# A change to a kernel

A Trainium2 kernel in raw Bass. Each change is traced through the code before it is run; then its result is given, and at the end why.

## The inputs

The reference program's inputs, by name, type and shape:

~~~text
L0_attn_a_x: float32 [8, 256, 256]
L0_attn_a_q_a_w: float32 [192, 256]
L0_attn_a_q_b_w: float32 [2048, 192]
L0_attn_a_kv_a_w: float32 [128, 256]
L0_attn_a_kv_b_w: float32 [3072, 64]
L0_attn_a_o_w: float32 [256, 2048]
L0_attn_b_wq: float32 [256, 16, 128]
L0_attn_b_wk: float32 [256, 16, 128]
L0_attn_b_wv: float32 [256, 16, 128]
L0_attn_b_wo: float32 [16, 128, 256]
L0_ffn_Wg: float32 [8, 256, 256]
L0_ffn_Wu: float32 [8, 256, 256]
L0_ffn_Wd: float32 [8, 256, 256]
L0_ffn_Wr: float32 [256, 8]
L0_ffn_temperature: float32 [1]
~~~

## The kernel

This version passes the check below. Parts that the changes do not touch are left out, as marked.

~~~python
from contextlib import ExitStack
import concourse.bass as bass
from concourse import mybir
import numpy as np
ALU = mybir.AluOpType
ACT = mybir.ActivationFunctionType
AX = mybir.AxisListType.X
F32 = mybir.dt.float32
F32R = mybir.dt.float32r
P = 128
B, T, D = 8, 256, 256
N = B * T
NT = N // P
KD = D // P
G = 512
NG = N // G
TG = G // P
BG = G // T
H = 16
HP = H // 2
# ... lines 21 to 34 left out
def norm_signals(nc, ctx, c, name):
    sem = lambda n: ctx.enter_context(nc.semaphore(f"{name}_{n}"))
    v = Core()
    v.moments, v.meanvar, v.shifted, v.rstd, v.normed = c.moments, c.meanvar, c.shifted, c.rstd, c.normed
    v.stats_done, v.var_done, v.rstd_done = sem("stats_done"), sem("var_done"), sem("rstd_done")
    v.normed_done, v.turned, v.hi_done, v.lo_done = sem("normed_done"), sem("turned"), sem("hi_done"), sem("lo_done")
    return v
def norm_stats(nc, c, v, dve, s):
    for i in range(TG):
        nc.vector.bn_stats(v.moments[:, i, :], c.x[:, s * TG + i, :]).then_inc(v.stats_done, 1)
    dve.wait_ge(v.stats_done, (2 * s + 1) * TG)
    for i in range(TG):
        nc.vector.bn_aggr(v.meanvar[:, s % 2, i, :], v.moments[:, i, :]).then_inc(v.stats_done, 1)
    dve.wait_ge(v.stats_done, (2 * s + 2) * TG)
    nc.vector.tensor_scalar(v.shifted[:, s % 2], v.meanvar[:, s % 2, :, 1], EPS, None, ALU.add).then_inc(v.var_done, 1)
# ... lines 50 to 56 left out
        ins = nc.vector.tensor_scalar(v.normed[:, i, :], c.x[:, s * TG + i, :], v.meanvar[:, s % 2, i, 0:1], v.rstd[:, s % 2, i:i + 1], ALU.subtract, ALU.mult)
# ... lines 58 to 74 left out
def matmul3(nc, out, left, right, start, stop):
    (lh, ll), (rh, rl) = left, right
    nc.tensor.matmul(out, ll, rh, start=start, stop=False)
    nc.tensor.matmul(out, lh, rl, start=False, stop=False)
    return nc.tensor.matmul(out, lh, rh, start=False, stop=stop)
def opening(nc, c, name, a, x, const, small, temperature, order, weights, stage, stage_in):
    with ExitStack() as ctx:
        sem = lambda n: ctx.enter_context(nc.semaphore(f"{name}_{n}"))
        sb = lambda n, s, d=F32: ctx.enter_context(nc.sbuf_tensor(f"{name}_{n}", s, d))
        small_in = sb("small_in", [P, KD, S_COLS])
        swapped = sb("swapped", [P, 2, G])
        x_in = [sem(f"x_in_{s}") for s in range(NG)]
        const_in, small_read, others_in, small_hi, small_lo = sem("const_in"), sem("small_read"), sem("others_in"), sem("small_hi"), sem("small_lo")
        half_set, wr_zero = sem("half_set"), sem("wr_zero")
        q1_ready, q2_ready, keys_ready = sem("q1_ready"), sem("q2_ready"), sem("keys_ready")
        q1_hi, q1_lo, q2_hi, q2_lo = sem("q1_hi"), sem("q1_lo"), sem("q2_hi"), sem("q2_lo")
        rope_read, swap_done, sin_done, rotated = sem("rope_read"), sem("swap_done"), sem("sin_done"), sem("rotated")
        keys_hi, keys_lo, turned, values_done = sem("keys_hi"), sem("keys_lo"), sem("turned"), sem("values_done")
        fold_ready, fold_hi = sem("fold_ready"), sem("fold_hi")
# ... lines 94 to 96 left out
        TURNED = lambda s: c.ps[:, 6 + s % 2, 0:TG * KVR]
        slot = lambda s: slice(s * G, (s + 1) * G)
        block = ctx.enter_context(nc.Block())
        @block.sync
        def _(sp):
            tiles = lambda s: slice(s * TG, (s + 1) * TG)
# ... lines 103 to 113 left out
        def _(pe):
# ... lines 115 to 118 left out
            def project(s, parts):
# ... lines 120 to 122 left out
                for m, out, read, count, ready in ((0, Q1, q1_lo, s, q1_ready), (1, Q2, q2_lo, s, q2_ready), (2, KEYS(s), swap_done, s - 1, keys_ready))[parts]:
                    after(pe, read, count)
                    col = slice(m * P, (m + 1) * P)
# ... lines 126 to 128 left out
            def turn_keys(s):
                pe.wait_ge(rope_read, s + 1)
                after(pe, values_done, s - 1)
                for i in range(TG):
                    t = s * TG + i
# ... lines 134 to 136 left out
            project(0, slice(0, 2))
            turn_rows(1)
            project(0, slice(2, 3))
            for s in range(1, NG):
                if s + 1 < NG:
                    turn_rows(s + 1)
                project(s, slice(0, 3))
# ... lines 144 to 146 left out
            for h, bank in ((0, Q1), (1, Q2)):
                fold_product(nc, bank, stage, h).then_inc(fold_ready, 1)
            turn_keys(NG - 1)
        @block.scalar
        def _(act):
# ... lines 152 to 156 left out
            def queries(s):
# ... lines 158 to 162 left out
                after(act, rotated, s - 1)
                swap_a(nc, KEYS(s), swapped[:, s % 2, :]).then_inc(swap_done, 1)
            def keys_values(s):
# ... lines 166 to 168 left out
                nc.scalar.copy(a.values[:, s * TG:(s + 1) * TG, :], TURNED(s).rearrange("p (t d) -> p t d", d=KVR)).then_inc(values_done, 1)
# ... lines 170 to 177 left out
            for h, bank in ((0, Q1), (1, Q2)):
                act.wait_ge(fold_ready, h + 1)
                fold_upper(nc, bank, stage, a.wh, h).then_inc(fold_hi, 1)
            keys_values(NG - 1)
        @block.vector
        def _(dve):
# ... lines 184 to 214 left out
            nc.vector.reciprocal(c.inv_temperature[:], c.temperature[:])
            for h, bank in ((0, Q1), (1, Q2)):
                dve.wait_ge(fold_hi, h + 1)
                fold_lower(nc, bank, stage, a.wh, a.wl, h)
# ... lines 219 to 221 left out
        def _(pool):
            def rotate(s):
                pool.wait_ge(swap_done, s + 1)
                after(pool, keys_lo, s - 1)
# ... lines 226 to 229 left out
                nc.gpsimd.tensor_tensor(a.keys[64:128, slot(s)], a.keys[64:128, slot(s)], swapped[64:128, s % 2, :], ALU.add).then_inc(rotated, 1)
# ... lines 231 to 244 left out
def fold_product(nc, bank, stage, h):
    r = slice(64 * h, 64 * h + 64)
    for m in range(2):
        ins = nc.tensor.matmul(bank[:, m * KVR:(m + 1) * KVR], stage[r, A_PASS + m * P:A_PASS + (m + 1) * P], stage[r, A_K:A_K + KVR], start=True, stop=True)
    return ins
def fold_parts(bank, stage, w, h):
    rot = stage[:, A_ROT:A_ROT + 4 * ROT].rearrange("p (m h d) -> p m h d", m=2, h=2)
    return ((w[:, :, h, 0:KVR], bank[:, 0:2 * KVR].rearrange("p (m d) -> p m d", m=2)), (w[:, :, h, KVR:P], rot[:, :, h]))
def fold_upper(nc, bank, stage, wh, h):
    for upper, source in fold_parts(bank, stage, wh, h):
        ins = nc.scalar.copy(upper, source)
    return ins
def fold_lower(nc, bank, stage, wh, wl, h):
    for (upper, source), (lower, _) in zip(fold_parts(bank, stage, wh, h), fold_parts(bank, stage, wl, h)):
        ins = nc.vector.tensor_tensor(lower, source, upper.bitcast(F32), ALU.subtract)
# ... lines 260 to 263 left out
ALL_ROWS, ROT_ROWS = slice(0, P), slice(64, P)
# ... lines 265 to 274 left out
def times_table(engine, c, out, src, rows, col):
    return engine.tensor_tensor(by_batch(out), by_batch(src), table(c, rows, col), ALU.mult)
def after(engine, semaphore, count):
    if not isinstance(count, int) or count > 0:
        engine.wait_ge(semaphore, count)
PAIRS = 4
def moved(it, s, j, by):
    at = PAIRS * s + j + by
    return it + at // (PAIRS * NG), at // PAIRS % NG, at % PAIRS
def attention_a(nc, c, name, a, weights, stage, stage_in, norm, ahead):
    with ExitStack() as ctx:
        sem = lambda n: ctx.enter_context(nc.semaphore(f"{name}_{n}"))
        sb = lambda n, s, d=F32: ctx.enter_context(nc.sbuf_tensor(f"{name}_{n}", s, d))
        wh, wl = a.wh, a.wl
        woh, wol = sb("woh", [P, D], F32R), sb("wol", [P, D], F32R)
# ... lines 290 to 292 left out
        negmax, total, inv = (sb(n, [P, PAIRS, 2]) for n in ("negmax", "total", "inv"))
        probs = sb("probs", [P, PAIRS, 2, T])
        probsT = sb("probsT", [P, 2, 2, T])
        mh, ml = sb("mh", [P, 2, G], F32R), sb("ml", [P, 2, G], F32R)
        fold_ready, fold_hi, fold_lo = sem("fold_ready"), sem("fold_hi"), sem("fold_lo")
        wo_ready, wo_hi, wo_lo = sem("wo_ready"), sem("wo_hi"), sem("wo_lo")
        proj_ready, rope_read, rotated, q_hi, q_lo = sem("proj_ready"), sem("rope_read"), sem("rotated"), sem("q_hi"), sem("q_lo")
        scores_ready, maxed, exp_done, inv_done, scaled = sem("scores_ready"), sem("maxed"), sem("exp_done"), sem("inv_done"), sem("scaled")
        turned, probsT_done, pv_done, mix_hi, mix_lo = sem("turned"), sem("probsT_done"), sem("pv_done"), sem("mix_hi"), sem("mix_lo")
        out_ready, out_added, swap_done, sin_done = sem("out_ready"), sem("out_added"), sem("swap_done"), sem("sin_done")
        S = lambda j: c.ps[:, j % 2, :]
# ... lines 304 to 306 left out
        OUT = c.ps[:, 7, :]
        folded_out = OUT[:, 0:D]
        LAST = (HP - 1, NG - 1, PAIRS - 1)
        slot_no = lambda it, s: it * NG + s
        pair_no = lambda it, s, j: (it * NG + s) * PAIRS + j
# ... lines 312 to 320 left out
        def _(pe):
            def fold_query(it, h):
                if h == 0:
                    pe.wait_ge(stage_in, 16 * (it + 1))
                after(pe, rope_read, 2 * NG * it + h - 1)
                after(pe, swap_done, 2 * NG * it + h - 1)
                fold_product(nc, PROJ(h), stage, h).then_inc(fold_ready, 1)
            def fold_output(it):
                after(pe, out_added, 2 * NG * it)
                for h in range(2):
                    ins = nc.tensor.matmul(folded_out[64 * h:64 * h + 64], stage[:, A_V + h * KVR:A_V + (h + 1) * KVR], stage[:, A_O + h * D:A_O + (h + 1) * D], start=True, stop=True)
                ins.then_inc(wo_ready, 1)
            def project(it, s, h):
                if s == 0:
                    after(pe, fold_lo, 2 * it + h - 1)
                after(pe, rope_read, 2 * slot_no(it, s) + h - 1)
                after(pe, swap_done, 2 * slot_no(it, s) + h - 1)
                g = slice(s * G, (s + 1) * G)
# ... lines 339 to 344 left out
            def scores(it, s, j):
                g = pair_no(it, s, j)
                h, b = j // 2, j % 2
                if b == 0:
                    pe.wait_ge(q_lo, 2 * slot_no(it, s) + h + 1)
                after(pe, exp_done, g - 1)
                keys = slice(s * G + b * T, s * G + (b + 1) * T)
                for q in range(2):
                    rows = slice(b * T + q * P, b * T + (q + 1) * P)
                    ins = matmul3(nc, S(j)[:, q * T:(q + 1) * T], (qh[:, s % 2, h, rows], ql[:, s % 2, h, rows]), (a.kh[:, keys], a.kl[:, keys]), True, True)
                ins.then_inc(scores_ready, 1)
            def turn(it, s, j):
                g = pair_no(it, s, j)
                pe.wait_ge(scaled, g + 1)
                after(pe, probsT_done, g)
                for q in range(2):
                    for k in range(2):
                        ins = nc.tensor.transpose(TURN[:, k * T + q * P:k * T + (q + 1) * P], probs[:, j, q, k * P:(k + 1) * P], c.ident)
                ins.then_inc(turned, 1)
            def mix(it, s, j):
                g = pair_no(it, s, j)
                h, b = j // 2, j % 2
                pe.wait_ge(probsT_done, g + 1)
                if j == 0:
                    after(pe, mix_lo, slot_no(it, s) - 1)
                for k in range(2):
                    ins = nc.tensor.matmul(MIX(s)[64 * h:64 * h + 64, b * T:(b + 1) * T], a.values[:, s * TG + b * 2 + k, :], probsT[:, j % 2, k, :], start=(k == 0), stop=(k == 1))
                ins.then_inc(pv_done, 1)
            def output(it, s, i, bank=OUT):
                n = slot_no(it, s)
                if i == 0:
                    pe.wait_ge(mix_lo, n + 1)
                    if s == 0:
                        pe.wait_ge(wo_lo, it + 1)
                if bank is OUT:
                    after(pe, out_added, 2 * n + i)
                else:
                    pe.wait_ge(exp_done, PAIRS * NG * HP)
                for t in range(2):
                    tok = slice((2 * i + t) * P, (2 * i + t + 1) * P)
                    ins = matmul3(nc, bank[:, t * D:(t + 1) * D], (mh[:, s % 2, tok], ml[:, s % 2, tok]), (woh[:], wol[:]), True, True)
                ins.then_inc(out_ready, 1)
            def step(it, s, j):
                first, last = it == 0 if isinstance(it, int) else False, it == HP - 1 if isinstance(it, int) else False
# ... lines 389 to 391 left out
                if not (first and s == 0 and j == 0):
                    mix(*moved(it, s, j, -1))
                if j == 0 and not (first and s <= 1):
                    output(*moved(it, s, 0, -2 * PAIRS)[:2], 1)
                if j == 2 and not (first and s == 0):
                    output(*moved(it, s, 0, -PAIRS)[:2], 0)
# ... lines 398 to 423 left out
            output(HP - 1, NG - 2, 1)
            norm_turn(nc, c, norm, pe, 1, norm_banks)
            output(HP - 1, NG - 1, 0, S(0))
            output(HP - 1, NG - 1, 1, S(1))
            norm_turn(nc, c, norm, pe, 2, norm_banks)
        @block.scalar
        def _(act):
# ... lines 431 to 433 left out
            def fold_output(it):
                act.wait_ge(wo_ready, it + 1)
                nc.scalar.copy(woh[:], folded_out).then_inc(wo_hi, 1)
            def swap(it, s, h):
                m = 2 * slot_no(it, s) + h
                act.wait_ge(rope_read, m + 1)
                after(act, rotated, m - 1)
                swap_a(nc, PROJ(h), swapped[:, h, :]).then_inc(swap_done, 1)
            def query_hi(it, s, h):
                n = slot_no(it, s)
                act.wait_ge(rotated, 2 * n + h + 1)
                after(act, scores_ready, PAIRS * (n - 2) + 2 * h + 2)
                nc.scalar.copy(qh[:, s % 2, h, :], raw[:, h, :]).then_inc(q_hi, 1)
            def exps(it, s, j):
                g = pair_no(it, s, j)
                act.wait_ge(maxed, g + 1)
                after(act, turned, g - PAIRS + 1)
                for q in range(2):
                    ins = nc.scalar.activation(probs[:, j, q, :], S(j)[:, q * T:(q + 1) * T], ACT.Exp, bias=negmax[:, j, q:q + 1], accum_out=total[:, j, q:q + 1])
                ins.then_inc(exp_done, 1)
            def take_turned(it, s, j):
                g = pair_no(it, s, j)
                act.wait_ge(turned, g + 1)
                after(act, pv_done, g - 1)
                nc.scalar.copy(probsT[:, j % 2].rearrange("p k t -> p (k t)"), TURN).then_inc(probsT_done, 1)
            def mixed_hi(it, s):
                n = slot_no(it, s)
                act.wait_ge(pv_done, PAIRS * (n + 1))
                after(act, out_ready, 2 * (n - 1))
                nc.scalar.copy(mh[:, s % 2, :], MIX(s)).then_inc(mix_hi, 1)
            def step(it, s, j):
                first, last = it == 0 if isinstance(it, int) else False, it == HP - 1 if isinstance(it, int) else False
# ... lines 466 to 468 left out
                if j == 1 and not (first and s == 0):
# ... lines 470 to 503 left out
        def _(dve):
# ... lines 505 to 507 left out
            def fold_output(it):
                dve.wait_ge(wo_hi, it + 1)
                nc.vector.tensor_tensor(wol[:], folded_out, woh[:].bitcast(F32), ALU.subtract).then_inc(wo_lo, 1)
            def rope(it, s, h):
                m = 2 * slot_no(it, s) + h
                dve.wait_ge(proj_ready, m + 1)
                after(dve, q_lo, m - 1)
                times_table(nc.vector, c, raw[:, h, :], PROJ(h), ALL_ROWS, C_COSA).then_inc(rope_read, 1)
            def row_max(it, s, j):
                dve.wait_ge(scores_ready, pair_no(it, s, j) + 1)
                nc.vector.tensor_reduce(negmax[:, j, :], S(j).rearrange("p (q t) -> p q t", q=2), AX, ALU.max, negate=True).then_inc(maxed, 1)
            def scale(it, s, j):
                g = pair_no(it, s, j)
                dve.wait_ge(exp_done, g + 1)
                nc.vector.reciprocal(inv[:, j, :], total[:, j, :]).then_inc(inv_done, 1)
                dve.wait_ge(inv_done, g + 1)
                for q in range(2):
                    ins = nc.vector.tensor_scalar(probs[:, j, q, :], probs[:, j, q, :], inv[:, j, q:q + 1], None, ALU.mult)
                ins.then_inc(scaled, 1)
            def mixed_lo(it, s):
                n = slot_no(it, s)
                dve.wait_ge(mix_hi, n + 1)
                nc.vector.tensor_tensor(ml[:, s % 2, :], MIX(s), mh[:, s % 2, :].bitcast(F32), ALU.subtract).then_inc(mix_lo, 1)
            def add_out(it, s, i, bank=OUT):
                dve.wait_ge(out_ready, 2 * slot_no(it, s) + i + 1)
                t = s * TG + 2 * i
                nc.vector.tensor_tensor(c.x[:, t:t + 2, :], bank.rearrange("p (t d) -> p t d", d=D), c.x[:, t:t + 2, :], ALU.add).then_inc(out_added, 1)
            def step(it, s, j):
                first, last = it == 0 if isinstance(it, int) else False, it == HP - 1 if isinstance(it, int) else False
                if j == 1 and not (first and s <= 1):
                    add_out(*moved(it, s, 0, -2 * PAIRS)[:2], 1)
                if not (last and s == NG - 1 and j >= 2):
                    row_max(*moved(it, s, j, 2))
                if not (last and s == NG - 1 and j == 3):
                    scale(*moved(it, s, j, 1))
# ... lines 543 to 548 left out
                if j == 3 and not (first and s == 0):
                    add_out(*moved(it, s, 0, -PAIRS)[:2], 0)
                if j == 1 and not (first and s == 0):
# ... lines 552 to 560 left out
            def normalise_stats(s):
                dve.wait_ge(out_added, 2 * slot_no(HP - 1, s) + 2)
# ... lines 563 to 571 left out
            scale(0, 0, 0)
# ... lines 573 to 577 left out
            add_out(HP - 1, NG - 2, 1)
# ... lines 579 to 582 left out
            add_out(HP - 1, NG - 1, 0, S(0))
            add_out(HP - 1, NG - 1, 1, S(1))
# ... lines 585 to 587 left out
        def _(pool):
            def finish_queries(n, s, h):
# ... lines 590 to 594 left out
                nc.gpsimd.tensor_tensor(rows, rows, other, ALU.add).then_inc(rotated, 1)
# ... lines 596 to 604 left out
def attention_b(nc, c, name, w_qkv, w_out, stage, wo_stage, stage_in, wo_in, own_norm, norm, ahead):
    W = T + P
    with ExitStack() as ctx:
        sem = lambda n: ctx.enter_context(nc.semaphore(f"{name}_{n}"))
        sb = lambda n, s, d=F32: ctx.enter_context(nc.sbuf_tensor(f"{name}_{n}", s, d))
        wh, wl = sb("wh", [P, 3, KD, 2 * P], F32R), sb("wl", [P, 3, KD, 2 * P], F32R)
        woh, wol = sb("woh", [P, 2, D], F32R), sb("wol", [P, 2, D], F32R)
# ... lines 612 to 625 stand in the diff
        PROJ = lambda i: c.ps[:, 3 + i % 2, :]
        MIX = lambda h: c.ps[:, 5 + h, :]
        OUT = c.ps[:, 7, :]
        span = [slice(0, P), slice(P, W)]
        flat = lambda w: w.rearrange("p a k d -> p (a k d)")
        parts = [slice(0, 2), slice(2, 3)]
        LAST = (HP - 1, NG - 1, PAIRS - 1)
        slot_no = lambda it, s: it * NG + s
        pair_no = lambda it, s, j: (it * NG + s) * PAIRS + j
        norm_banks = [PROJ(0), PROJ(1)]
        own_banks = [MIX(1), OUT]
# ... lines 637 to 646 left out
        def _(pe):
            def project(it, s, i):
                n = slot_no(it, s)
# ... lines 650 to 654 left out
                else:
                    after(pe, values_done, 2 * n + i - 1)
                col = slice((i // 2) * P, (i // 2) * P + P)
                g = slice(s * G, (s + 1) * G)
# ... lines 659 to 661 left out
            def project_values(it, s, i):
                n = slot_no(it, s)
# ... lines 664 to 667 left out
                for t in range(2):
                    tok = slice(s * G + (2 * i + t) * P, s * G + (2 * i + t + 1) * P)
                    for k in range(KD):
                        ins = matmul3(nc, PROJ(i)[:, t * 2 * P:(t + 1) * 2 * P], (c.xh[:, k, tok], c.xl[:, k, tok]), (wh[:, 2, k, :], wl[:, 2, k, :]), k == 0, k == KD - 1)
                ins.then_inc(vproj_ready, 1)
            def scores(it, s, j):
                g = pair_no(it, s, j)
                h, b = j // 2, j % 2
                if b == 0:
                    pe.wait_ge(rotated, 4 * slot_no(it, s) + 2 * h + 2)
                after(pe, maxed, g - 1)
                for q in range(2):
                    ins = nc.tensor.matmul(S(j)[:, span[q]], qk[:, s % 2, 2 * h, b * T + q * P:b * T + (q + 1) * P], qk[:, s % 2, 2 * h + 1, b * T:b * T + (q + 1) * P], start=True, stop=True)
# ... lines 681 to 687 stand in the diff
                ins.then_inc(turned, 1)
            def mix(it, s, j):
                n, g = slot_no(it, s), pair_no(it, s, j)
                h, b = j // 2, j % 2
                pe.wait_ge(probsT_done, g + 1)
                if j == 0:
                    pe.wait_ge(values_done, 2 * n + 2)
                if b == 0:
                    after(pe, mix_lo, 2 * n + h - 1)
                out = MIX(h)[:, b * T:(b + 1) * T]
# ... lines 698 to 717 stand in the diff
                if not (last and s == NG - 1 and j >= 2):
                    scores(*moved(it, s, j, 2))
                turn(it, s, j)
                if not (first and s == 0 and j == 0):
                    mix(*moved(it, s, j, -1))
                nxt = moved(it, s, 0, PAIRS)[:2]
                if j == 0 and not (last and s == NG - 1):
                    project(*nxt, 2)
# ... lines 726 to 733 stand in the diff
                if last and s == 3 and j == 0:
                    pe.wait_ge(values_done, 2 * NG * HP)
                    norm_turn(nc, c, norm, pe, 0, norm_banks)
            def head_pair(it):
                for s in range(NG):
                    for j in range(PAIRS):
                        step(it, s, j)
            project(0, 0, 0)
            project(0, 0, 1)
# ... lines 743 to 749 left out
            project(0, 1, 1)
            scores(0, 0, 0)
            scores(0, 0, 1)
            pe.wait_ge(own_norm.lo_done, KD * NG)
            head_pair(0)
            with pe.Fori(1, HP - 1) as it:
# ... lines 756 to 765 stand in the diff
            def split_hi(it, part):
                act.wait_ge(stage_in, 16 * (it + 1))
                if part == 0:
                    after(act, proj_ready, 4 * NG * it)
                else:
                    after(act, vproj_ready, 2 * NG * it)
# ... lines 772 to 778 stand in the diff
                act.wait_ge(rope_read, m + 1)
                after(act, rotated, m - 1)
                swap_b(nc, PROJ(i), swapped[:, i % 2, :]).then_inc(swap_done, 1)
            def exps(it, s, j):
                g = pair_no(it, s, j)
                act.wait_ge(maxed, g + 1)
                for q in range(2):
                    ins = nc.scalar.activation(probs[:, j, span[q]], probs[:, j, span[q]], ACT.Exp, scale=-1.0, bias=negmax[:, j, q:q + 1], accum_out=total[:, j, q:q + 1])
                ins.then_inc(exp_done, 1)
            def take_turned(it, s, j):
                g = pair_no(it, s, j)
                act.wait_ge(turned, g + 1)
                after(act, pv_done, g - 1)
                nc.scalar.copy(probsT[:, j % 2, :], TURN).then_inc(probsT_done, 1)
            def take_values(it, s, i):
                n = slot_no(it, s)
                act.wait_ge(vproj_ready, 2 * n + i + 1)
                after(act, pv_done, PAIRS * (n - 1))
                nc.scalar.copy(values[:, s % 2, 2 * i:2 * i + 2, :], PROJ(i).rearrange("p (t d) -> p t d", t=2)).then_inc(values_done, 1)
# ... lines 798 to 804 stand in the diff
                take_turned(it, s, j)
                if not (last and s == NG - 1 and j >= 2):
                    exps(*moved(it, s, j, 2))
                if j == 0 and not (first and s == 0):
                    mixed_hi(*moved(it, s, 0, -PAIRS)[:2], 1)
                if j == 0 and not (last and s == NG - 1):
                    swap(*moved(it, s, 0, PAIRS)[:2], 2)
                    swap(*moved(it, s, 0, PAIRS)[:2], 3)
                if j == 2:
                    mixed_hi(it, s, 0)
                if j in (1, 2) and not (last and s == NG - 1):
                    take_values(*moved(it, s, 0, PAIRS)[:2], j - 1)
                if j == 3 and not (last and s >= NG - 2):
                    swap(*moved(it, s, 0, 2 * PAIRS)[:2], 0)
                    swap(*moved(it, s, 0, 2 * PAIRS)[:2], 1)
                if s == NG - 2 and not last and j in (1, 3):
                    split_hi(it + 1, j // 2)
                if s == 0 and j == 3:
                    split_wo(it)
                if last and s == 3 and j == 0:
                    norm_hi(nc, c, norm, act, 0, norm_banks)
            def head_pair(it):
                for s in range(NG):
                    for j in range(PAIRS):
                        step(it, s, j)
            split_hi(0, 0)
            split_hi(0, 1)
# ... lines 832 to 851 left out
        def _(dve):
# ... lines 853 to 855 left out
            def split_wo(it):
                dve.wait_ge(wo_hi, it + 1)
                nc.vector.tensor_tensor(wol[:], wo_stage[:], woh[:].bitcast(F32), ALU.subtract).then_inc(wo_lo, 1)
            def rope(it, s, i):
                m = 4 * slot_no(it, s) + i
                dve.wait_ge(proj_ready, m + 1)
                times_table(nc.vector, c, qk[:, s % 2, i, :], PROJ(i), ALL_ROWS, C_COSB).then_inc(rope_read, 1)
            def row_max(it, s, j):
                g = pair_no(it, s, j)
                after(dve, turned, g - PAIRS + 1)
                dve.wait_ge(scores_ready, g + 1)
                for q in range(2):
# ... lines 868 to 899 stand in the diff
                        rope(*moved(it, s, 0, PAIRS)[:2], 3)
                    if s == NG - 1 and not last:
                        split_lo(it + 1, 1)
                if j == 1 and not (first and s == 0):
                    mixed_lo(*moved(it, s, 0, -PAIRS)[:2], 1)
                if s == NG - 2 and not last and j == 2:
                    split_lo(it + 1, 0)
                if j == 3:
                    mixed_lo(it, s, 0)
                    if last and s >= 2:
                        norm_rows(nc, c, norm, dve, s - 2)
                    if not (last and s >= NG - 2):
                        rope(*moved(it, s, 0, 2 * PAIRS)[:2], 0)
# ... lines 913 to 924 stand in the diff
                    for j in range(PAIRS):
                        step(it, s, j)
            norm_stats(nc, c, own_norm, dve, 2)
            split_lo(0, 0)
            norm_rows(nc, c, own_norm, dve, 2)
# ... lines 930 to 932 left out
                rope(0, 0, i)
            norm_lo(nc, c, own_norm, dve, 2, own_banks)
            norm_rows(nc, c, own_norm, dve, 3)
            norm_lo(nc, c, own_norm, dve, 3, own_banks)
            rope(0, 1, 0)
# ... lines 938 to 953 stand in the diff
        def _(pool):
            norm_rstd(nc, c, own_norm, pool, 2)
            norm_rstd(nc, c, own_norm, pool, 3)
            pool.wait_ge(own_norm.rstd_done, NG)
            with pool.Fori(0, HP) as it:
                for s in range(NG):
                    for i in range(4):
# ... lines 961 to 966 left out
                        nc.gpsimd.tensor_tensor(rows, rows, other, ALU.add).then_inc(rotated, 1)
            for s in range(NG):
                norm_rstd(nc, c, norm, pool, s)
def experts(nc, c, name, weights, stage, stage_in, own_norm, ahead=(), norm=None, result=None):
    with ExitStack() as ctx:
        sem = lambda n: ctx.enter_context(nc.semaphore(f"{name}_{n}"))
        sb = lambda n, s, d=F32: ctx.enter_context(nc.sbuf_tensor(f"{name}_{n}", s, d))
# ... lines 974 to 979 left out
        products_ready, flat_done, logits_ready = sem("products_ready"), sem("flat_done"), sem("logits_ready")
        chained, distances_exp = sem("chained"), sem("distances_exp")
# ... lines 982 to 985 left out
        w_hi, w_lo, col_done = sem("w_hi"), sem("w_lo"), sem("col_done")
        gated, silu_done, hid_done, hi_done, lo_done = sem("gated"), sem("silu_done"), sem("hid_done"), sem("hi_done"), sem("lo_done")
        out_ready, out_added, stored = sem("out_ready"), sem("out_added"), sem("stored")
        GATE = lambda m: c.ps[:, 2 * m, :]
        UP = lambda m: c.ps[:, 2 * m + 1, :]
        OUT = lambda i: c.ps[:, 4 + i, :].rearrange("p (t d) -> p t d", d=D)
# ... lines 992 to 998 left out
        def _(sp):
# ... lines 1000 to 1004 left out
            if result:
                out, stored = result
                for s in range(NG):
                    sp.wait_ge(out_added, 2 * (8 * (TURNS - 1) + 4 + s) + 2)
                    t = slice(s * TG, (s + 1) * TG)
# ... lines 1010 to 1018 left out
        def _(pe):
            def router_products():
                for s in range(NG):
# ... lines 1022 to 1025 left out
                    g = slice(s * G, (s + 1) * G)
# ... lines 1027 to 1035 left out
            def gate_up(it, e, s, first=False):
# ... lines 1037 to 1039 left out
                g = slice(s * G, (s + 1) * G)
                for m in range(2):
                    if not first:
                        pe.wait_ge(hid_done, 2 * n + m - 1)
                    f = slice(m * P, (m + 1) * P)
# ... lines 1045 to 1048 left out
            def down(it, e, s, first=False):
                n = 8 * it + 4 * e + s
                pe.wait_ge(lo_done, 2 * n + 2)
                if first:
                    pe.wait_ge(chained, 2)
                for i in range(2):
                    if not first:
                        pe.wait_ge(out_added, 2 * n + i - 1)
                    for t in range(2):
                        tok = slice((2 * i + t) * P, (2 * i + t + 1) * P)
                        for k in range(KD):
                            ins = matmul3(nc, OUT(i)[:, t, :], (hh[:, s % 2, k, tok], hl[:, s % 2, k, tok]), (wh[:, e, 2, k, :], wl[:, e, 2, k, :]), k == 0, k == KD - 1)
                    ins.then_inc(out_ready, 1)
            def turn(it, first, last):
                for e in range(2):
                    for s in range(NG):
# ... lines 1065 to 1067 left out
                        down(it, e, s, first and e == 0 and s == 0)
# ... lines 1069 to 1078 left out
        def _(act):
# ... lines 1080 to 1083 left out
            def router_exps():
                act.wait_ge(chained, 3)
                nc.scalar.activation(inh[:], z[:], ACT.Exp, scale=-1.0).then_inc(distances_exp, 1)
                act.wait_ge(chained, 7)
                nc.scalar.activation(near[:], dist[:], ACT.Exp, scale=-1.0 / 0.1)
                nc.scalar.activation(far[:], dist[:], ACT.Exp, scale=-1.0 / 0.3).then_inc(distances_exp, 1)
            def split_hi(it, e):
                act.wait_ge(stage_in[e], 16 * (it + 1))
                if not (isinstance(it, int) and it == 0):
                    act.wait_ge(out_ready, 2 * (8 * it + 4 * e - 4))
# ... lines 1094 to 1100 left out
            def hidden_hi(it, e, s, m):
                n = 8 * it + 4 * e + s
                act.wait_ge(hid_done, 2 * n + m + 1)
                if not (isinstance(it, int) and it == 0 and e == 0 and s < 2):
                    act.wait_ge(out_ready, 2 * (n - 1))
# ... lines 1106 to 1128 left out
        def _(dve):
            done = [0]
            def step(ins):
                done[0] += 1
                ins.then_inc(chained, 1)
                dve.wait_ge(chained, done[0])
            v = nc.vector
            row = lambda ap: ap[:].unsqueeze(2).to_broadcast([P, NT, E])
            def router_distances():
                dve.wait_ge(logits_ready, 1)
                step(v.tensor_copy(z[:], LOGITS[:, :, 0:E]))
                step(v.tensor_tensor(z[:], LOGITS[:, :, E:2 * E], z[:], ALU.add))
                step(v.tensor_scalar(z[:], z[:], c.inv_temperature[:, 0:1], None, ALU.mult))
                dve.wait_ge(distances_exp, 1)
                step(v.tensor_scalar(inh[:], inh[:], 1.0, None, ALU.add))
                step(v.reciprocal(inh[:], inh[:]))
                step(v.tensor_scalar(inh[:], inh[:], GOLDEN_CENTER, None, ALU.subtract))
                step(v.scalar_tensor_tensor(out=dist[:], in0=inh[:], scalar=-1.0, in1=inh[:], op0=ALU.mult, op1=ALU.max))
                step(v.tensor_scalar(lo_side[:], z[:], LOGIT_LOWER, None, ALU.is_ge))
                step(v.tensor_scalar(hi_side[:], z[:], 0.0, None, ALU.is_le))
                step(v.tensor_tensor(lo_side[:], lo_side[:], hi_side[:], ALU.mult))
                dve.wait_ge(distances_exp, 2)
                step(v.tensor_tensor(near[:], near[:], lo_side[:], ALU.mult))
                step(v.tensor_reduce(wsum[:], near[:], AX, ALU.add))
                step(v.tensor_scalar(none[:], wsum[:], 1e-8, None, ALU.is_lt))
            def pick(chosen, among):
                step(v.tensor_reduce(most[:], among[:], AX, ALU.max))
                step(v.tensor_tensor(place[:], among[:], row(most), ALU.is_equal))
                step(v.tensor_tensor(place[:], place[:], c.order[:].unsqueeze(1).to_broadcast([P, NT, E]), ALU.mult))
                step(v.tensor_reduce(most[:], place[:], AX, ALU.max))
                step(v.tensor_tensor(chosen[:], place[:], row(most), ALU.is_equal))
            def router_picks():
                pick(greatest, far)
                step(v.scalar_tensor_tensor(out=rest[:], in0=greatest[:], scalar=-4.0, in1=far[:], op0=ALU.mult, op1=ALU.add))
                pick(second, rest)
                step(v.tensor_tensor(greatest[:], greatest[:], second[:], ALU.add))
            def router_weights():
                step(v.tensor_tensor(part[:], far[:], greatest[:], ALU.mult))
                step(v.tensor_reduce(some[:], part[:], AX, ALU.add))
                step(v.tensor_scalar(some[:], some[:], 1e-8, None, ALU.max))
                step(v.reciprocal(some[:], some[:]))
                step(v.tensor_tensor(part[:], part[:], row(some), ALU.mult))
                step(v.tensor_tensor(part[:], part[:], row(none), ALU.mult))
                step(v.tensor_scalar(none[:], none[:], -1.0, 1.0, ALU.mult, ALU.add))
                step(v.tensor_tensor(near[:], near[:], row(none), ALU.mult))
                step(v.tensor_tensor(near[:], near[:], part[:], ALU.add))
                step(v.tensor_reduce(wsum[:], near[:], AX, ALU.add))
                step(v.tensor_scalar(wsum[:], wsum[:], 1e-8, None, ALU.max))
                step(v.reciprocal(wsum[:], wsum[:]))
                step(v.tensor_tensor(gate[:], near[:], row(wsum), ALU.mult))
# ... lines 1179 to 1181 left out
            def hidden_rows(it, e, s, m):
# ... lines 1183 to 1187 left out
                nc.vector.tensor_tensor(hidden[:, m, :], UP(m), silu[:, m, :], ALU.mult).then_inc(hid_done, 1)
# ... lines 1189 to 1192 left out
            def add_out(it, e, s):
                n = 8 * it + 4 * e + s
                if s == 0:
                    dve.wait_ge(col_done, 2 * it + e + 1)
                for i in range(2):
                    dve.wait_ge(out_ready, 2 * n + i + 1)
                    for t in range(2):
                        at = s * TG + 2 * i + t
                        ins = nc.vector.scalar_tensor_tensor(out=c.x[:, at, :], in0=OUT(i)[:, t, :], scalar=col[:, e, at:at + 1], in1=c.x[:, at, :], op0=ALU.mult, op1=ALU.add)
                    ins.then_inc(out_added, 1)
# ... lines 1203 to 1205 left out
            def normalise(s):
                dve.wait_ge(out_added, 2 * (8 * (TURNS - 1) + 4 + s) + 2)
                norm_stats(nc, c, norm, dve, s)
                norm_rows(nc, c, norm, dve, s)
            def turn(it, first, last):
                for e in range(2):
                    for s in range(NG):
# ... lines 1213 to 1220 left out
                        if first and e == 0 and s == 0:
                            router_picks()
                        if first and e == 0 and s == 1:
                            router_weights()
                            take_weights(0, 0)
                        if not (first and e == 0 and s == 0):
                            add_out(*((it, e, s - 1) if s else (it, 0, NG - 1) if e == 1 else (it - 1, 1, NG - 1)))
                        if s == 0 and not (first and e == 0):
# ... lines 1229 to 1239 left out
            add_out(TURNS - 1, 1, NG - 1)
            if norm:
                norm_lo(nc, c, norm, dve, 1, norm_banks)
def hybrid_kernel(nc, x, const, order, small, temperature, wa, wb_qkv, wb_out, wf, out):
    with ExitStack() as ctx:
        sb = lambda n, s, d=F32: ctx.enter_context(nc.sbuf_tensor(n, s, d))
        c = Core()
        c.x = sb("x", [P, NT, D])
# ... lines 1248 to 1254 left out
        c.minus_half = sb("minus_half", [P, TG])
        a_stage = sb("a_stage", [P, A_COLS])
        b_stage = sb("b_stage", [P, 3, KD, 2 * P])
        bo_stage = sb("bo_stage", [P, 2, D])
# ... lines 1259 to 1261 left out
        stored = [ctx.enter_context(nc.semaphore(f"stored_{s}")) for s in range(NG)]
        c.moments, c.meanvar = sb("moments", [P, TG, 6]), sb("meanvar", [P, 2, TG, 2])
        c.shifted, c.rstd = sb("shifted", [P, 2, TG]), sb("rstd", [P, 2, TG])
        c.normed = sb("normed", [P, TG, D])
        norm2, norm3, norm4 = (norm_signals(nc, ctx, c, n) for n in ("norm2", "norm3", "norm4"))
        c.ps = ctx.enter_context(nc.psum_tensor("ps", [P, 8, 512], F32))
# ... lines 1268 to 1279 left out
def constants():
# ... lines 1281 to 1292 left out
    mult = np.float32((1.0 / 128.0) ** 0.5)
    for r in (0, 64):
        const[r:r + 64, C_COSB:C_COSB + T] = np.cos(rad) * mult
    const[0:64, C_SINB:C_SINB + T] = -np.sin(rad) * mult
    const[64:128, C_SINB:C_SINB + T] = np.sin(rad) * mult
# ... lines 1298 to 1301 left out
def kernel(**inputs):
# ... lines 1303 to 1322 left out
    ow = w["L0_attn_a_o_w"].T.reshape(HP, 2, VD, D).transpose(0, 2, 1, 3).reshape(HP, P, 2 * D)
# ... lines 1324 to 1326 left out
    wb_out = _np.ascontiguousarray(w["L0_attn_b_wo"].reshape(HP, 2, P, D).transpose(0, 2, 1, 3))
# ... lines 1328 to 1330 left out
    arrays = {
        "x_in": _np.ascontiguousarray(w["L0_attn_a_x"]).reshape(N, D),
# ... lines 1333 to 1337 left out
    out = nc.dram_tensor("out_0", (N, D), _mybir.dt.float32, kind="ExternalOutput").ap()
    hybrid_kernel(nc, *args, out)
    r = _run(nc, [arrays], core_ids=[0])
    return r.results[0]["out_0"].reshape(B, T, D)
~~~

## The check

Each version is built for the chip and then run in the instruction-level simulator with its race detector on. The run must end, and the outputs must be finite and agree with the reference within bounds. A version can fail by a data race, a semaphore race, a deadlock, NaN or inf, wrong values, a read of memory that it has not written, or a refusal by the build. The simulator fills memory that was never written with NaN and refuses most reads of bytes that still belong to an earlier tile. The race detector takes semaphore waits and drains, with what follows from them, as order. Queue order serves between TensorE's matmuls and transposes, except in the row-tile case below; on another engine it does not order a compute instruction's write after an earlier compute instruction's read, whatever the distance. It also counts as data races, when nothing orders them, two engines on one PSUM bank and 32-partition quadrant, reads included; two matmuls from different row tiles of one tiling mode into one bank and quadrant; and two Pool instructions in which different Q7 cores both read or both write the same 16 partitions, the cores being counted from each operand's start partition. A wait on an engine's compute instruction covers its earlier compute instructions. Most reads of SBUF or PSUM bytes last written under another tensor's name are refused, padding included.

## Change 1, to the kernel above

~~~diff
--- before.py
+++ after.py
@@ -612,14 +612,15 @@
         qk = sb("qk", [P, 2, 4, G])
         swapped = sb("swapped", [P, 2, G])
         values = sb("values", [P, 2, TG, 2 * P])
-        negmax, total, inv = (sb(n, [P, PAIRS, 2]) for n in ("negmax", "total", "inv"))
+        negmax, total = (sb(n, [P, PAIRS, 2]) for n in ("negmax", "total"))
+        inv = sb("inv", [P, NG, PAIRS, 2])
         probs, probsT = sb("probs", [P, PAIRS, W]), sb("probsT", [P, 2, W])
         mh, ml = sb("mh", [P, 2, 2, G], F32R), sb("ml", [P, 2, 2, G], F32R)
         w_hi, w_lo, wo_hi, wo_lo = sem("w_hi"), sem("w_lo"), sem("wo_hi"), sem("wo_lo")
         proj_ready, rope_read, rotated, values_done = sem("proj_ready"), sem("rope_read"), sem("rotated"), sem("values_done")
-        scores_ready, maxed, exp_done, inv_done, scaled = sem("scores_ready"), sem("maxed"), sem("exp_done"), sem("inv_done"), sem("scaled")
+        scores_ready, maxed, exp_done, inv_done = sem("scores_ready"), sem("maxed"), sem("exp_done"), sem("inv_done")
         turned, probsT_done, pv_done, mix_hi, mix_lo = sem("turned"), sem("probsT_done"), sem("pv_done"), sem("mix_hi"), sem("mix_lo")
-        vproj_ready, out_ready, out_added = sem("vproj_ready"), sem("out_ready"), sem("out_added")
+        vproj_ready, out_ready, half_added, out_added = sem("vproj_ready"), sem("out_ready"), sem("half_added"), sem("out_added")
         swap_done, sin_done = sem("swap_done"), sem("sin_done")
         S = lambda j: c.ps[:, j % 2, :]
         TURN = c.ps[:, 2, 0:W]
@@ -681,7 +682,7 @@
                 ins.then_inc(scores_ready, 1)
             def turn(it, s, j):
                 g = pair_no(it, s, j)
-                pe.wait_ge(scaled, g + 1)
+                pe.wait_ge(exp_done, g + 1)
                 after(pe, probsT_done, g)
                 for i in range(3):
                     ins = nc.tensor.transpose(TURN[:, i * P:(i + 1) * P], probs[:, j, i * P:(i + 1) * P], c.ident)
@@ -698,20 +699,18 @@
                 v = lambda k: values[:, s % 2, 2 * b + k, h * P:(h + 1) * P]
                 nc.tensor.matmul(out, v(0), probsT[:, j % 2, 0:T], start=True, stop=False)
                 nc.tensor.matmul(out[:, P:T], v(1), probsT[:, j % 2, T:W], start=False, stop=True).then_inc(pv_done, 1)
-            def output(it, s, i, bank=OUT):
+            def output(it, s, t, bank=OUT, before=1):
                 n = slot_no(it, s)
-                if i == 0:
+                if t == 0:
                     pe.wait_ge(mix_lo, 2 * n + 2)
                     if s == 0:
                         pe.wait_ge(wo_lo, it + 1)
-                if bank is OUT:
-                    after(pe, out_added, 2 * n + i)
-                else:
+                if bank is not OUT:
                     pe.wait_ge(exp_done, PAIRS * NG * HP)
-                for t in range(2):
-                    tok = slice((2 * i + t) * P, (2 * i + t + 1) * P)
-                    for h in range(2):
-                        ins = matmul3(nc, bank[:, t * D:(t + 1) * D], (mh[:, s % 2, h, tok], ml[:, s % 2, h, tok]), (woh[:, h, :], wol[:, h, :]), h == 0, h == 1)
+                after(pe, out_added, TG * n + t + 1 - before)
+                tok = slice(t * P, (t + 1) * P)
+                for h in range(2):
+                    ins = matmul3(nc, bank[:, h * D:(h + 1) * D], (mh[:, s % 2, h, tok], ml[:, s % 2, h, tok]), (woh[:, h, :], wol[:, h, :]), True, True)
                 ins.then_inc(out_ready, 1)
             def step(it, s, j):
                 first, last = it == 0 if isinstance(it, int) else False, it == HP - 1 if isinstance(it, int) else False
@@ -726,8 +725,10 @@
                     project(*nxt, 3)
                 if j in (1, 2) and not (last and s == NG - 1):
                     project_values(*nxt, j - 1)
-                if j >= 2 and not (first and s == 0) and not (last and s == NG - 1 and j == 3):
+                if j >= 2 and not (first and s == 0):
                     output(*moved(it, s, 0, -PAIRS)[:2], j - 2)
+                if j <= 1 and not (first and s <= 1):
+                    output(*moved(it, s, 0, -2 * PAIRS)[:2], j + 2)
                 if j == 3 and not (last and s >= NG - 2):
                     project(*moved(it, s, 0, 2 * PAIRS)[:2], 0)
                     project(*moved(it, s, 0, 2 * PAIRS)[:2], 1)
@@ -756,10 +757,13 @@
                 head_pair(it)
             head_pair(HP - 1)
             mix(*LAST)
-            output(HP - 1, NG - 2, 1)
+            output(HP - 1, NG - 2, 2)
+            output(HP - 1, NG - 2, 3, S(0), 3)
             norm_turn(nc, c, norm, pe, 1, norm_banks)
-            output(HP - 1, NG - 1, 0, S(0))
-            output(HP - 1, NG - 1, 1, S(1))
+            output(HP - 1, NG - 1, 0, S(1), 3)
+            output(HP - 1, NG - 1, 1, OUT, 3)
+            output(HP - 1, NG - 1, 2, S(0), 3)
+            output(HP - 1, NG - 1, 3, S(1), 3)
             norm_turn(nc, c, norm, pe, 2, norm_banks)
         @block.scalar
         def _(act):
@@ -772,7 +776,7 @@
                 nc.scalar.copy(flat(wh[:, parts[part]]), flat(stage[:, parts[part]])).then_inc(w_hi, 1)
             def split_wo(it):
                 act.wait_ge(wo_in, 16 * (it + 1))
-                after(act, out_ready, 2 * NG * it)
+                after(act, out_ready, TG * NG * it)
                 nc.scalar.copy(woh[:], wo_stage[:]).then_inc(wo_hi, 1)
             def swap(it, s, i):
                 m = 4 * slot_no(it, s) + i
@@ -798,7 +802,7 @@
             def mixed_hi(it, s, h):
                 n = slot_no(it, s)
                 act.wait_ge(pv_done, PAIRS * n + 2 * h + 2)
-                after(act, out_ready, 2 * (n - 1))
+                after(act, out_ready, TG * (n - 1))
                 nc.scalar.copy(mh[:, s % 2, h, :], MIX(h)).then_inc(mix_hi, 1)
             def step(it, s, j):
                 first, last = it == 0 if isinstance(it, int) else False, it == HP - 1 if isinstance(it, int) else False
@@ -868,32 +872,31 @@
                     mask = c.const[:, C_MASK + (1 - q) * P:C_MASK + 2 * P]
                     ins = nc.vector.tensor_tensor_reduce(out=probs[:, j, span[q]], in0=S(j)[:, span[q]], in1=mask, scale=-1.0, scalar=3e38, op0=ALU.add, op1=ALU.min, accum_out=negmax[:, j, q:q + 1])
                 ins.then_inc(maxed, 1)
-            def scale(it, s, j):
-                g = pair_no(it, s, j)
-                dve.wait_ge(exp_done, g + 1)
-                nc.vector.reciprocal(inv[:, j, :], total[:, j, :]).then_inc(inv_done, 1)
-                dve.wait_ge(inv_done, g + 1)
-                for q in range(2):
-                    ins = nc.vector.tensor_scalar(probs[:, j, span[q]], probs[:, j, span[q]], inv[:, j, q:q + 1], None, ALU.mult)
-                ins.then_inc(scaled, 1)
+            def invert(it, s, j):
+                dve.wait_ge(exp_done, pair_no(it, s, j) + 1)
+                nc.vector.reciprocal(inv[:, s, j, :], total[:, j, :]).then_inc(inv_done, 1)
             def mixed_lo(it, s, h):
                 n = slot_no(it, s)
                 dve.wait_ge(mix_hi, 2 * n + h + 1)
                 nc.vector.tensor_tensor(ml[:, s % 2, h, :], MIX(h), mh[:, s % 2, h, :].bitcast(F32), ALU.subtract).then_inc(mix_lo, 1)
-            def add_out(it, s, i, bank=OUT):
-                dve.wait_ge(out_ready, 2 * slot_no(it, s) + i + 1)
-                t = s * TG + 2 * i
-                nc.vector.tensor_tensor(c.x[:, t:t + 2, :], bank.rearrange("p (t d) -> p t d", d=D), c.x[:, t:t + 2, :], ALU.add).then_inc(out_added, 1)
+            def add_out(it, s, t, bank=OUT):
+                u, at = TG * slot_no(it, s) + t, s * TG + t
+                dve.wait_ge(out_ready, u + 1)
+                dve.wait_ge(inv_done, PAIRS * (slot_no(it, s) + 1))
+                for h, done in ((0, half_added), (1, out_added)):
+                    if h == 1:
+                        dve.wait_ge(half_added, u + 1)
+                    nc.vector.scalar_tensor_tensor(out=c.x[:, at, :], in0=bank[:, h * D:(h + 1) * D], scalar=inv[:, s, 2 * h + t // 2, t % 2:t % 2 + 1], in1=c.x[:, at, :], op0=ALU.mult, op1=ALU.add).then_inc(done, 1)
             def step(it, s, j):
                 first, last = it == 0 if isinstance(it, int) else False, it == HP - 1 if isinstance(it, int) else False
                 if not (last and s == NG - 1 and j == 3):
-                    scale(*moved(it, s, j, 1))
-                if j == 0 and not (first and s <= 1):
-                    add_out(*moved(it, s, 0, -2 * PAIRS)[:2], 1)
-                if j == 3 and not (first and s == 0):
-                    add_out(*moved(it, s, 0, -PAIRS)[:2], 0)
+                    invert(*moved(it, s, j, 1))
                 if not (last and s == NG - 1 and j >= 2):
                     row_max(*moved(it, s, j, 2))
+                if j >= 2 and not (first and s == 0):
+                    add_out(*moved(it, s, 0, -PAIRS)[:2], j - 2)
+                if j <= 1 and not (first and s <= 1):
+                    add_out(*moved(it, s, 0, -2 * PAIRS)[:2], j + 2)
                 if j == 0:
                     if not (last and s == NG - 1):
                         rope(*moved(it, s, 0, PAIRS)[:2], 2)
@@ -913,12 +916,12 @@
                         rope(*moved(it, s, 0, 2 * PAIRS)[:2], 1)
                 if s == 1 and j == 0:
                     split_wo(it)
-                if last and (s, j) in ((2, 1), (3, 1)):
+                if last and (s, j) in ((2, 2), (3, 2)):
                     normalise_stats(s - 2)
                 if last and s == 3 and j == 1:
                     norm_lo(nc, c, norm, dve, 0, norm_banks)
             def normalise_stats(s):
-                dve.wait_ge(out_added, 2 * slot_no(HP - 1, s) + 2)
+                dve.wait_ge(out_added, TG * slot_no(HP - 1, s) + TG)
                 norm_stats(nc, c, norm, dve, s)
             def head_pair(it):
                 for s in range(NG):
@@ -938,16 +941,19 @@
             rope(0, 1, 1)
             row_max(0, 0, 0)
             row_max(0, 0, 1)
-            scale(0, 0, 0)
+            invert(0, 0, 0)
             for it in range(HP):
                 head_pair(it)
             mixed_lo(HP - 1, NG - 1, 1)
-            add_out(HP - 1, NG - 2, 1)
+            add_out(HP - 1, NG - 2, 2)
+            add_out(HP - 1, NG - 2, 3, S(0))
             normalise_stats(NG - 2)
             norm_lo(nc, c, norm, dve, 1, norm_banks)
             norm_rows(nc, c, norm, dve, NG - 2)
-            add_out(HP - 1, NG - 1, 0, S(0))
-            add_out(HP - 1, NG - 1, 1, S(1))
+            add_out(HP - 1, NG - 1, 0, S(1))
+            add_out(HP - 1, NG - 1, 1, OUT)
+            add_out(HP - 1, NG - 1, 2, S(0))
+            add_out(HP - 1, NG - 1, 3, S(1))
             normalise_stats(NG - 1)
             norm_lo(nc, c, norm, dve, NG - 2, norm_banks)
         @block.gpsimd
~~~

### Trace

1. Hunks in order.
 - Buffers: `inv` grows to `[P, NG, PAIRS, 2]`. `scaled` goes and `half_added` comes.
 - PE `turn`: the wait moves from `scaled` to `exp_done`.
 - PE `output`: one 128-token tile per call, head h in columns `h*D`, both groups start=True, and the wait becomes `out_added >= TG*n + t + 1 - before`.
 - PE `step`: t=0,1 go at j=2,3 of the next slot, and t=2,3 at j=0,1 of the slot after that.
 - PE tail: banks S(0), S(1), OUT, S(0), S(1) in rotation.
 - ACT: `split_wo` waits for `TG*NG*it` and `mixed_hi` for `TG*(n-1)` on `out_ready`.
 - DVE: `invert` replaces `scale`, `add_out` becomes two `scalar_tensor_tensor` per tile, and `step`, `normalise_stats` and the tail follow.

2. Constants: T=256, G=512, NG=4, TG=4, PAIRS=4, HP=8. There are 4 outputs per slot and 16 per head pair. The order issued is (s-1,0) at step (s,2), (s-1,1) at (s,3), (s-1,2) at (s+1,0), (s-1,3) at (s+1,1), then (s,0) at (s+1,2). It is sequential, so `TG*n + t` counts exactly the earlier tiles.

3. Is the deferred scale the right number? Tile t of a slot has batch b=t//2 and half q=t%2, and pair j=2h+b. The scalar is `inv[:, s, 2 * h + t // 2, t % 2:...]`, the same pair and half. Row scaling by a per-token value commutes with the output projection when each head stays separate, and the heads have separate columns. The values agree.

4. Does head 1's start=True harm head 0 in bank 7? The PSUM page of the Trainium skill says that the flag clears written bits and not data. Head 0's three matmuls are finished by then, so its sum stays. In `scalar_tensor_tensor` only `in0` is PSUM; `inv` and `c.x` are SBUF. Legal.

5. Was `scaled` guarding anything else? `total[:, j]` is read by `invert(g-4)` and rewritten by `exps(g)`. `exps(g)` waits `maxed >= g+1`, and `row_max(g)` is issued on DVE in step g-2, behind `invert(g-4)` in step g-5. The wait covers it. `probs` is rewritten by `row_max(g)` only after `turned >= g-3`, and that transpose waited for `exp_done`. Both close.

6. Is `inv` rewritten while still read? `add_out(it,3,3)` runs at step (it+1,1,1) and `invert(it+1,3,0)` at step (it+1,2,3). In between, `add_out(it+1,0,0)` waits `half_added >= u+1` on a later DVE instruction, which covers the earlier reads. For s=0 the gap is longer. The read after write is held by `inv_done >= PAIRS*(slot+1)`. The `c.x` read in head 1 follows the `half_added` wait on head 0. No race here.

7. `mixed_hi(it,s,0)` at ACT step (s,2) needs `out_ready >= 4*(n-1)`, that is, the last output (s-2,3), issued at PE step (s,1). PE's `turn(s,1)` needs `probsT_done` through (s,0), done by ACT at step (s,0), before (s,2). It closes. `mixed_hi(s-1,1)` at ACT step (s,0) needs output (s-3,3), issued at PE step (s-1,1). It also closes.

8. Can `split_wo` be met? The ACT step still has:
 `if s == 0 and j == 3: split_wo(it)`
 and `split_wo` has `after(act, out_ready, TG * NG * it)`.
 For it=0 the count is 0 and there is no wait. For it=1 it asks `out_ready >= 16`. Outputs are numbered 4n+t+1, so the 16th is slot n=3, t=3, that is `output(0, 3, 3)`.

9. Where does PE issue it? From `if j <= 1 and not (first and s <= 1): output(*moved(it, s, 0, -2 * PAIRS)[:2], j + 2)`. For it=1, s=1, j=1: at = 4-8 = -4, which gives it 1-1=0 and slot (-4//4)%4 = 3, with t=3. So the 16th output is in PE step (1,1,1). Before the change, both halves of slot 3 were issued at j=2 and j=3 of step (1,0), which met ACT's wait in step (1,0,3).

10. What must PE pass first in step (1,1,1)? The body runs `scores`, then `turn(it, s, j)`, then `mix`, then the outputs. `turn(1,1,1)` has g = (1*4+1)*4+1 = 21 and waits `probsT_done >= 21`. The 21st increment is `take_turned` of pair 20 = (1,1,0). ACT issues this in its step (1,1,0), unguarded.

11. ACT's queue: step (1,0,3) holds `take_turned` of pair 19, `exps` of pair 21, a swap pair, then `split_wo(1)`. `take_turned` of pair 20 is behind it. The wait stands in ACT's own stream, so it holds everything after it. With `out_ready` at 15 at most, ACT waits for PE's output 16, and PE waits in `turn` for `probsT_done` 21 while only 20 have come.

12. Can another increment break the cycle? `out_ready` is incremented only in `output`; the tail calls come after all head pairs. `probsT_done` is incremented only in `take_turned`. PE reaches the point: `turn(1,1,0)` needs `probsT_done` 20 and has it, and output 15 in step (1,1,0) can be issued once its `out_added` wait for 14 is met. DVE is no way out either, since its `split_wo` in step (1,1,0) waits for `wo_hi` 2, which ACT never gives. The cycle holds on every schedule.

13. Does anything fail earlier? In head pair 0 the guards skip the missing outputs: (0,0) starts at step (0,1,2) and (0,2) at step (0,2,0). The banks are ordered by `out_added` and `out_ready`. The tail with its S(0)/S(1) rotation lies beyond the cycle and is never reached. Left-out lines of ACT's driver loop cannot be checked, but the steps run in s, j order by `head_pair`.

14. Weighing: the numbers and the races traced above close. The wait in `split_wo` for a count that now comes five pair-steps later, past a `turn` that depends on ACT, does not close. The forecast is a hang in the second head pair of `attention_b`, with ACT and PE waiting on each other.

Verdict before the run: it deadlocks (chance of passing: 3 in 100).

### Result

The version deadlocked.

~~~text
DeadlockException: Deadlock detected!
simulate(): machine quiescent with 15 timeline(s) still parked — deadlock:
  Core 0: ACT waits for PE, PE waits for ACT.
  The program has branches, so an instruction said to be still to come may never run.
  Core 0: ACT is stuck at I-8358 (TensorCopy, kernel.py:780): ab_out_ready (Sem226) is 15 and must be >= 16. PE I-6815 (Matmult, kernel.py:79) adds 1 on each pass of its loop, and PE is stuck in that loop at I-6995; 37 more instructions would add to it.
  Core 0: PE is stuck at I-6995 (Matmult, kernel.py:688): ab_probsT_done (Sem221) is 20 and must be >= 21. ACT I-8248 (TensorCopy, kernel.py:796
~~~

## Trying a fix

Steps 8 to 11 found it: ACT at line 780 needs `ab_out_ready` 16 and has 15; PE at line 688 needs `ab_probsT_done` 21 and has 20. Both `split_wo` copies must run after the sixteenth output at (1,1,1), yet before PE's `wo_lo` wait at (1,1,2) can pass; here both calls are moved to step (1,1,1).

~~~diff
--- before.py
+++ after.py
@@ -824,5 +824,5 @@
                 if s == NG - 2 and not last and j in (1, 3):
                     split_hi(it + 1, j // 2)
-                if s == 0 and j == 3:
+                if s == 1 and j == 1:
                     split_wo(it)
                 if last and s == 3 and j == 0:
@@ -915,5 +915,5 @@
                         rope(*moved(it, s, 0, 2 * PAIRS)[:2], 0)
                         rope(*moved(it, s, 0, 2 * PAIRS)[:2], 1)
-                if s == 1 and j == 0:
+                if s == 1 and j == 1:
                     split_wo(it)
                 if last and (s, j) in ((2, 2), (3, 2)):
~~~

ACT now issues `take_turned` of pairs 20 and 21 before its wait, so PE can issue output 16. DVE adds tiles 15 and 16 before waiting for `wo_hi`, and supplies `wo_lo` before PE's next head pair output. The weights are still overwritten only after their last use. The risks are left-out SP loads of `wo_stage` and the tail, which has not yet run; its bank counts 121 to 125 appear to close. Chance of passing: 88 in 100.

The patched version passed the check.

The run confirms that the program ends with values within bounds and no race reported, tail rotation included; the patched version was not run on a chip. The patch cures the cycle. It gives up some of the early weight splitting: ACT's call moves two steps later and DVE's one, so `wo_lo` now comes one DVE step before PE's use. No run tested either move alone, but by the printed lines DVE's is needed: ACT's `exps` in step (1,1,1) waits for DVE's `row_max` there.

## Why change 1 failed

A wait in one engine's stream must not need work that waits on later instructions of that stream. The code's queues give the rule. Before change 1, PE issued the last output of a head pair in step (1,0,3), behind a `turn` that needed no `take_turned` later than pair 18's, which stands ahead of `split_wo` on ACT.

A chip would hang too: the Trainium skill's page on debugging hangs names unsatisfiable waits as a cause.

The trace in hindsight. The forecast was right, and steps 8 to 12 decided it.

Step 14 is false in "a count that now comes five pair-steps later": from (1,0,3) to (1,1,1) is two pair-steps. Step 6 is false in "For s=0 the gap is longer": from `add_out(it,0,3)` in step (it,2,1) to `invert(it+1,0,0)` in (it,3,3) is six pair-steps, the same as for s=3, (it+1,1,1) to (it+1,2,3). Neither changes the finding.

Step 13 admits that ACT's left-out driver loop was not seen, and says that the tail is never reached. The deadlock fits the assumed step order, and the patched version ran the tail and passed.

To carry over. When a change delays an instruction that increments a cumulative count, find every wait on that count in the other engines' streams, and check that the supplier's own earlier waits need nothing queued behind the waits found, directly or through another engine.
